# A change to a kernel

A Trainium2 kernel in Tile for eight cores. Each change is traced through the code before it is run; then its result is given, and at the end why.

## The inputs

From the reference program:

~~~python
kernel_name = 'mk_hybrid_d1_jaxref_r8_f5436a'
~~~

The reference program's inputs, by name, type and shape, before any split over the cores:

~~~text
L0_attn_a_x: bfloat16 [1, 2048, 256]
L0_attn_a_w_q: bfloat16 [256, 256]
L0_attn_a_w_k: bfloat16 [256, 256]
L0_attn_a_w_v: bfloat16 [256, 256]
L0_attn_a_w_o: bfloat16 [256, 256]
L0_attn_b_weight_qkv: bfloat16 [768, 256]
L0_attn_b_weight_out: bfloat16 [256, 256]
L0_ffn_SU_ug: bfloat16 [256]
L0_ffn_SU_dp: bfloat16 [1024]
L0_ffn_Wscale_ug: bfloat16 [2048]
L0_ffn_Wscale_dp: bfloat16 [256]
L0_ffn_W_up: bfloat16 [1024, 256]
L0_ffn_W_gate: bfloat16 [1024, 256]
L0_ffn_W_down: bfloat16 [256, 1024]
~~~

## The kernel

This version passes the check below.

~~~python
import numpy as np
import ml_dtypes
from contextlib import ExitStack
import concourse.bass as bass
import concourse.tile as tile
from concourse import mybir
bf = mybir.dt.bfloat16
f32 = mybir.dt.float32
ACT = mybir.ActivationFunctionType
OP = mybir.AluOpType
ET = mybir.EngineType
ALL = ("core_a", "core_b", "hbm")
GROUPS = [list(range(8))]
EPS = 1e-5
SMAX = 78.0
KW = 544
def input_shard_spec():
    return {
        "L0_ffn_W_up": (ALL, None),
        "L0_ffn_W_gate": (ALL, None),
        "L0_ffn_W_down": (ALL, None),
        "L0_ffn_Wscale_dp": (ALL,),
        "L0_attn_b_weight_out": (ALL, None),
    }
def _hadamard(n):
    h = np.array([[1.0]])
    while h.shape[0] < n:
        h = np.block([[h, h], [h, -h]])
    return h
def kernel(tc, ins, outs):
    nc = tc.nc
    out = outs[0]
    x = ins["L0_attn_a_x"]
    b16 = ml_dtypes.bfloat16
    ctab_np = np.zeros((128, 384 + 64 + 128), np.float32)
    ctab_np[:, 448:576] = np.kron(np.eye(8), np.ones((16, 16)))
    ctab_np[:, 0:128] = np.eye(128)
    ctab_np[:, 128:256] = _hadamard(128)
    ctab_np[:, 256:384] = -_hadamard(128)
    for r in range(2):
        for i in range(16):
            ctab_np[64 * r + i, 384 + np.arange(4) * 16 + i] = 1.0
    ctab = nc.inline_tensor(ctab_np.astype(b16), name="ctab")
    h8_np = np.einsum("ab,po->pbao", _hadamard(8), np.eye(32) / 32).reshape(32, 2048)
    h8tab = nc.inline_tensor(h8_np.astype(b16), name="h8tab")
    m4_np = np.stack([((np.arange(128) // 16) % 4 == m) * 1.0 for m in range(4)], 1).astype(np.float32)
    eyetab = nc.inline_tensor(np.eye(128, dtype=np.float32), name="eyetab")
    m4tab = nc.inline_tensor(m4_np, name="m4tab")
    kktab = nc.inline_tensor(np.arange(1024, dtype=np.float32)[None, :], name="kktab")
    qtok_np = (8 * np.arange(128)[None, :, None] + np.arange(8)[:, None, None]).astype(np.float32)
    qtab = nc.inline_tensor(qtok_np, name="qtab")
    mt_np = np.zeros((8, 128, 128), np.float32)
    for c in range(8):
        for r in range(2):
            for i in range(16):
                mt_np[c, 64 * r + i, :] = np.where(8 * i + c - np.arange(128) >= 0, 0.0, -30000.0)
    mtab = nc.inline_tensor(mt_np.astype(b16), name="mtab")
    pid = nc.sync.partition_id()
    with ExitStack() as st:
        cp = st.enter_context(tc.sbuf_pool(name="cp", bufs=1))
        wp = st.enter_context(tc.sbuf_pool(name="wp", bufs=3))
        pps = st.enter_context(tc.psum_pool(name="pps", bufs=2))
        ppa = st.enter_context(tc.psum_pool(name="ppa", bufs=1))
        ppm = st.enter_context(tc.psum_pool(name="ppm", bufs=1))
        turn = [0, None]
        def mm_tile(shape, dtype=f32):
            turn[0] ^= 1
            return ppm.tile(shape, dtype, name="mm", tag="mm%d" % (turn[0] if turn[1] is None else turn[1]))
        ct = cp.tile([128, 576], bf, name="ct")
        m4 = cp.tile([128, 4], f32, name="m4")
        mT = cp.tile([128, 128], bf, name="mT")
        xo = cp.tile([128, 2, 256], bf, name="xo")
        xa_ = cp.tile([128, 256], bf, name="xa_")
        xr = cp.tile([128, 256], bf, name="xr")
        xs = [cp.tile([128, 256], bf, name="x%d" % g) for g in range(2)]
        wq = cp.tile([128, 2, 256], bf, name="wq")
        wk = cp.tile([128, 2, 256], bf, name="wk")
        wv = cp.tile([128, 2, 256], bf, name="wv")
        wo = cp.tile([128, 2, 256], bf, name="wo")
        def wview(name):
            return ins[name].rearrange("(c p) f -> p c f", p=128)
        def chunk_view(lo):
            return x[0, lo:lo + 1024, :].rearrange("(e p) d -> e p d", p=128)[bass.ds(pid, 1), :, :].rearrange("e p d -> p (e d)")
        nc.scalar.dma_start(out=xs[0][:], in_=x[0, 0:128, :])
        xov = x[0].rearrange("(h i e) d -> i h e d", h=2, e=8)
        nc.sync.dma_start(out=xo[:], in_=xov[:, :, bass.ds(pid, 1), :].rearrange("i h e d -> i h (e d)"))
        nc.scalar.dma_start(out=ct[:], in_=ctab[:, :])
        nc.sync.dma_start(out=xa_[:], in_=chunk_view(0))
        nc.scalar.dma_start(out=wk[:], in_=wview("L0_attn_a_w_k"))
        nc.sync.dma_start(out=wq[:], in_=wview("L0_attn_a_w_q"))
        nc.scalar.dma_start(out=wv[:], in_=wview("L0_attn_a_w_v"))
        nc.sync.dma_start(out=mT[:], in_=mtab[bass.ds(pid, 1), :, :].rearrange("e p f -> p (e f)"))
        nc.sync.dma_start(out=xs[1][:], in_=x[0, 128:256, :])
        nc.sync.dma_start(out=xr[:], in_=chunk_view(1024))
        wu = cp.tile([128, 2, 256], bf, name="wu")
        wd = cp.tile([32, 1024], bf, name="wd")
        wob = cp.tile([32, 256], bf, name="wob")
        h8 = cp.tile([32, 2048], bf, name="h8")
        wvb = cp.tile([128, 2, 256], bf, name="wvb")
        wsc = cp.tile([128, 2], bf, name="wsc")
        wsd = cp.tile([32, 1], bf, name="wsd")
        su = cp.tile([128, 2], bf, name="su")
        sdp = cp.tile([128, 8], bf, name="sdp")
        nc.gpsimd.dma_start(out=m4[:], in_=m4tab[:, :])
        eye32 = cp.tile([128, 128], f32, name="eye32")
        nc.sync.dma_start(out=wu[:, 0, :], in_=ins["L0_ffn_W_up"][:, :])
        nc.sync.dma_start(out=wu[:, 1, :], in_=ins["L0_ffn_W_gate"][:, :])
        nc.sync.dma_start(out=wd[:], in_=ins["L0_ffn_W_down"][:, :])
        nc.sync.dma_start(out=h8[:], in_=h8tab[:, :])
        nc.sync.dma_start(out=wob[:], in_=ins["L0_attn_b_weight_out"][:, :])
        nc.sync.dma_start(out=wvb[:], in_=ins["L0_attn_b_weight_qkv"].rearrange("(t c p) e -> t p c e", t=3, p=128)[2])
        with nc.allow_non_contiguous_dma(reason="small scale vectors"):
            nc.sync.dma_start(out=wsc[:], in_=ins["L0_ffn_Wscale_ug"].rearrange("(g c p) -> p g c", g=2, c=8)[:, :, bass.ds(pid, 1)].rearrange("p g c -> p (g c)"))
            nc.sync.dma_start(out=wsd[:], in_=ins["L0_ffn_Wscale_dp"].rearrange("(p f) -> p f", f=1))
            nc.sync.dma_start(out=su[:], in_=ins["L0_ffn_SU_ug"].rearrange("(c p) -> p c", p=128))
            nc.sync.dma_start(out=sdp[:], in_=ins["L0_ffn_SU_dp"].rearrange("(c p) -> p c", p=128))
        nc.sync.dma_start(out=wo[:], in_=wview("L0_attn_a_w_o"))
        nc.sync.dma_start(out=eye32[:], in_=eyetab[:, :])
        ident = ct[:, 0:128]
        Hm = ct[:, 128:256]
        Hn = ct[:, 256:384]
        same_head = ct[:, 448:576]
        irep = ct[:, 384:448].rearrange("p (m q) -> p m q", m=4)
        nhalf = cp.tile([128, 4], f32, name="nhalf")
        warm = cp.tile([128, 512], bf, name="warm")
        every = cp.tile([128, 8, 832], bf, name="every")
        kvl = [cp.tile([128, KW], bf, name="kv%d" % j) for j in range(2)]
        kvs = [cp.tile([128, KW], bf, name="kvs%d" % j) for j in range(2)]
        kvr = [cp.tile([128, 8 * KW], bf, name="kvr%d" % j) for j in range(2)]
        qm = [[cp.tile([128, 4, 128], bf, name="qm%d%d" % (h, g)) for g in range(2)] for h in range(2)]
        OW = [264, 256]
        og = [cp.tile([128, 8, OW[b]], bf, name="og%d" % b) for b in range(2)]
        bmax = cp.tile([128, 4], f32, name="bmax")
        rr = cp.tile([128, 2], f32, name="rr")
        sr = cp.tile([128, 2, 128], bf, name="sr")
        qs, qy, ql = ([cp.tile([128, 2, 128], bf, name="%s%d" % (n, h)) for h in range(2)] for n in ("qs", "qy", "ql"))
        def kv_of(j):
            return (kvl[j], 0) if j < 2 else (kvr[j // 8], (j % 8) * KW)
        def kt(j, r, hg):
            t, o = kv_of(j)
            return t[64 * r:64 * r + 64, o + hg * 128:o + (hg + 1) * 128]
        def vaug(j, h):
            t, o = kv_of(j)
            return t[:, o + 256 + 17 * h:o + 288 + 17 * h]
        cols = [0]
        def mm(o, **kw):
            cols[0] += int(np.prod(o.shape[1:]))
            nc.tensor.matmul(o, **kw)
        def tr(o, i, idn):
            cols[0] += 128
            nc.tensor.transpose(o, i, idn)
        def ln_stats(src, mv):
            s6 = wp.tile([128, 6], f32, name="s6")
            nc.vector.bn_stats(s6[:], src)
            nc.vector.bn_aggr(mv, s6[:])
        def ln_rstd(mv, rs, n):
            ve = wp.tile([128, 4], f32, name="ve")
            nc.gpsimd.tensor_scalar(ve[:, 0:n], mv[:, 0:n, 1], EPS, 1.0, op0=OP.add, op1=OP.mult)
            nc.gpsimd.tensor_tensor(rs[:, 0:n], ve[:, 0:n], nhalf[:, 0:n], op=OP.pow)
        def norm_dve(dst, src, mv, rs, i):
            nc.vector.tensor_scalar(dst, src, mv[:, i, 0:1], rs[:, i:i + 1], op0=OP.subtract, op1=OP.mult)
        def transposes(src):
            pt = mm_tile([128, 2, 128], bf)
            for c in range(2):
                tr(pt[:, c, :], src[:, c * 128:(c + 1) * 128], ident)
            return pt
        def kv_mm(xnT, pk, pv):
            for hg in range(2):
                for c in range(2):
                    mm(pk[:, hg * 128:(hg + 1) * 128], lhsT=wk[:, c, hg * 128:(hg + 1) * 128], rhs=xnT[:, c, :], start=(c == 0), stop=(c == 1))
            for c in range(2):
                mm(pv, lhsT=xnT[:, c, :], rhs=wv[:, c, :], start=(c == 0), stop=(c == 1))
        acc = [ppa.tile([128, 4, 128], f32, name="acc%d" % b, tag="acc%d" % b) for b in range(2)]
        first = [[True] * 4, [True] * 4]
        def make_sets(b, j):
            n = 128 - max(0, 16 * (j - 8 * b))
            return [(b, j, (0,)), (b, j, (1,))] if n > 64 else [(b, j, (0, 1))]
        def emit_scores(s):
            b, j, hgs = s
            jd = j - 8 * b
            q0 = max(0, 16 * jd)
            n = 128 - q0
            ps = pps.tile([128, 2, 512], f32, name="ps", tag="ps")
            for hi, hg in enumerate(hgs):
                ov = [ps[:, r, hi * 4 * n:(hi + 1) * 4 * n].rearrange("p (m q) -> p m q", m=4) for r in range(2)]
                for r in range(2):
                    nc.tensor.matmul(ov[r], lhsT=kt(j, r, hg), rhs=qm[b][hg][64 * r:64 * r + 64, :, q0:128], start=True, stop=(jd < 0))
                if jd >= 0:
                    for r in range(2):
                        nc.tensor.matmul(ov[r][:, :, 0:16], lhsT=mT[64 * r:64 * r + 64, :], rhs=irep[64 * r:64 * r + 64, :, :], start=False, stop=True)
            w = len(hgs) * 4 * n
            pt = wp.tile([128, 2, 512], bf, name="pt", tag="pt", bufs=4)
            nc.scalar.activation(pt[:, :, 0:w], ps[:, :, 0:w], ACT.Exp)
            return pt
        def emit_pv(s, pt, last):
            b, j, hgs = s
            q0 = max(0, 16 * (j - 8 * b))
            n = 128 - q0
            for hi, hg in enumerate(hgs):
                for r in range(2):
                    for m in range(4):
                        h = hg * 8 + r * 4 + m
                        o = (hi * 4 + m) * n
                        nc.tensor.matmul(acc[b][32 * m:32 * m + 32, hg * 2 + r, q0:128], lhsT=vaug(j, h), rhs=pt[:, r, o:o + n],
                                         start=first[b][m], stop=last, skip_group_check=True, tile_position=(0, 32 * m))
                        first[b][m] = False
        def fill(s, n):
            b, j, hgs = s
            hg = hgs[-1]
            while n > 0:
                w = 2 if n > 128 else 1
                n -= 256
                nc.tensor.matmul(acc[b][0:32, hg * 2:hg * 2 + w, :], lhsT=warm[:, 0:32], rhs=warm[:, 0:w * 128], start=False, stop=False,
                                 skip_group_check=True, tile_position=(0, 0))
        done = set()
        xnk = {}
        def ones(dst):
            nc.gpsimd.memset(dst[:, 256:528].rearrange("p (h a) -> p h a", a=17)[:, :, 16:17], 1.0)
            nc.gpsimd.memset(dst[:, 528:KW], 1.0)
        def src_of(j):
            return {"a": xa_, "r": xr, 0: xs[0], 1: xs[1]}[j][:]
        def act_mean(src, nm):
            junk = wp.tile([128, 256], bf, name="junk")
            nc.scalar.activation(junk[:], src, ACT.Copy, scale=-1.0 / 256, accum_out=nm)
        def act_var(src, nm, ss):
            junk = wp.tile([128, 256], bf, name="junk")
            nc.scalar.activation(junk[:], src, ACT.Square, bias=nm, accum_out=ss)
        def rstd_ss(ss, rs):
            ve = wp.tile([128, 1], f32, name="ves")
            nc.gpsimd.tensor_scalar(ve[:], ss, 1.0 / 256, EPS, op0=OP.mult, op1=OP.add)
            nc.gpsimd.tensor_tensor(rs, ve[:], nhalf[:, 0:1], op=OP.pow)
        def norm_nm(eng, dst, src, nm, rs):
            eng.tensor_scalar(dst, src, nm, rs, op0=OP.add, op1=OP.mult)
        def chunk_T(j):
            pt = transposes(xnk[j])
            xnT = wp.tile([128, 2, 128], bf, name="xnTk")
            nc.vector.tensor_copy(xnT[:], pt[:])
            xnk[j] = xnT
        def v_evac(eng, dst, pk):
            eng(dst[:, 256:528].rearrange("p (h a) -> p h a", a=17)[:, :, 0:16], pk[:, 256:512].rearrange("p (h a) -> p h a", a=16))
        def chunk_KV(j, act=False):
            dst = {"a": kvs[0], "r": kvs[1], 1: kvl[1]}[j]
            if act:
                pk = pps.tile([128, 512], f32, name="ps", tag="ps")
            else:
                pk = mm_tile([128, 512])
            kv_mm(xnk[j], pk[:, 0:256], pk[:, 256:512])
            ev = (lambda o, i: nc.scalar.activation(o, i, ACT.Copy)) if act else nc.vector.tensor_copy
            ev(dst[:, 0:256], pk[:, 0:256])
            v_evac(ev, dst, pk)
            done.add(j)
        def bcast(dst, src):
            with tc.collective(replica_groups=GROUPS, shared_outs=[dst], sems=1) as cc:
                (recv,) = cc.sems
                inc = cc.remote_dma_broadcast_einops(dst, src, remote_sem=recv, repeat="R p f -> S p R f")
                cc.wait_inc(recv, inc, acquire=[dst])
        def share_kv(i):
            bcast(kvr[i][:].rearrange("p (r f) -> p r f", r=8), kvs[i][:])
            done.update(range(max(2, 8 * i), 8 * i + 8))
        def q_ln(h):
            mv = wp.tile([128, 1, 2], f32, name="mvq")
            rs = wp.tile([128, 1], f32, name="rsq")
            ln_stats(xo[:, h, :], mv[:, 0, :])
            ln_rstd(mv, rs, 1)
            return mv, rs
        def q_bound(h, g, yb):
            mm(yb[:, g, :], lhsT=sr[:, g, :], rhs=qy[h][:, g, :], start=True, stop=True, skip_group_check=True)
        def q_limit(h, g, yb):
            nc.vector.scalar_tensor_tensor(ql[h][:, g, :], yb[:, g, :], SMAX * SMAX / 256, qs[h][:, g, :], op0=OP.is_le, op1=OP.mult)
        def q_variants(h, g, ms):
            for m in ms:
                nc.vector.tensor_scalar(qm[h][g][:, m, :], ql[h][:, g, :], m4[:, m:m + 1], None, op0=OP.mult)
        def q_flag():
            for h in range(2):
                yb = mm_tile([128, 2, 128])
                for g in range(2):
                    q_bound(h, g, yb)
                nc.vector.tensor_reduce(bmax[:, 2 * h:2 * h + 2], yb[:], axis=mybir.AxisListType.X, op=OP.max)
        def q_mm(xnT, outs_):
            for hg in range(2):
                for c in range(2):
                    mm(outs_[hg], lhsT=wq[:, c, hg * 128:(hg + 1) * 128], rhs=xnT[:, c, :], start=(c == 0), stop=(c == 1))
        def gen_weights():
            wsh = cp.tile([128, 832], bf, name="wsh")
            dg = wp.tile([128, 2, 128], bf, name="dg")
            wscf = wp.tile([128, 2], f32, name="wscf")
            suf = wp.tile([128, 2], f32, name="suf")
            wsdf = wp.tile([32, 1], f32, name="wsdf")
            dgd = wp.tile([32, 2048], bf, name="dgd")
            nc.vector.tensor_copy(wscf[:], wsc[:])
            nc.vector.tensor_scalar(suf[:], su[:], 1.0 / 16, None, op0=OP.mult)
            nc.vector.tensor_copy(wsdf[:], wsd[:])
            for g in range(2):
                nc.vector.tensor_scalar(dg[:, g, :], ident, wscf[:, g:g + 1], None, op0=OP.mult)
            yield
            nc.vector.tensor_scalar(dgd[:], h8[:], wsdf[:, 0:1], None, op0=OP.mult)
            pt = mm_tile([128, 2, 2, 128])
            for g in range(2):
                for hf in range(2):
                    mm(pt[:, g, hf, :], lhsT=wu[:, g, hf * 128:(hf + 1) * 128], rhs=dg[:, g, :], start=True, stop=True)
            T = wp.tile([128, 2, 2, 128], bf, name="Tug")
            nc.vector.tensor_copy(T[:], pt[:])
            yield
            ph = mm_tile([128, 2, 2, 128])
            for hf in range(2):
                mm(ph[:, :, hf, :], lhsT=Hm, rhs=T[:, :, 0, :], start=True, stop=False)
                mm(ph[:, :, hf, :], lhsT=(Hm if hf == 0 else Hn), rhs=T[:, :, 1, :], start=False, stop=True)
            wug = wsh[:, 0:512].rearrange("p (g h i) -> p g h i", g=2, h=2)
            for hf in range(2):
                nc.vector.tensor_scalar(wug[:, :, hf, :], ph[:, :, hf, :], suf[:, hf:hf + 1], None, op0=OP.mult)
            yield
            pd = mm_tile([128, 8, 32])
            for bb in range(8):
                mm(pd[:], lhsT=wd[:, bb * 128:(bb + 1) * 128], rhs=dgd[:, bb * 256:(bb + 1) * 256], start=(bb == 0), stop=(bb == 7))
            cur = wp.tile([128, 8, 32], bf, name="bf0")
            nc.vector.tensor_copy(cur[:], pd[:])
            yield
            pw = mm_tile([128, 2, 32])
            for c in range(2):
                mm(pw[:, c, :], lhsT=wob[:, c * 128:(c + 1) * 128], rhs=ident[0:32, 0:32], start=True, stop=True)
            wobT = wp.tile([128, 2, 32], bf, name="wobT")
            nc.vector.tensor_copy(wobT[:], pw[:])
            yield
            pw2 = mm_tile([128, 2, 32])
            for eh in range(2):
                for c in range(2):
                    mm(pw2[:, eh, :], lhsT=wvb[:, c, eh * 128:(eh + 1) * 128], rhs=wobT[:, c, :], start=(c == 0), stop=(c == 1))
            nc.vector.tensor_copy(wsh[:, 768:832].rearrange("p (a o) -> p a o", a=2), pw2[:])
            yield
            pd2 = mm_tile([128, 8, 32])
            mm(pd2[:], lhsT=Hm, rhs=cur[:], start=True, stop=True)
            nc.vector.tensor_tensor(wsh[:, 512:768].rearrange("p (a o) -> p a o", a=8), pd2[:], sdp[:, :, None].broadcast_to([128, 8, 32]), op=OP.mult)
            yield
            bcast(every[:], wsh[:])
            done.add("w")
            yield
            q_flag()
        ftile = [None]
        def keep(t2, n):
            if t2:
                for _ in range(n):
                    mm(ftile[0][:], lhsT=warm[:, 0:128], rhs=warm[:], start=True, stop=True)
        def lnT(src, t2, n, scale=True):
            mv = wp.tile([128, 1, 2], f32, name="mvt")
            rs = wp.tile([128, 1], f32, name="rst")
            ln_stats(src, mv[:, 0, :])
            keep(t2, n)
            ln_rstd(mv, rs, 1)
            yield
            xn = wp.tile([128, 256], bf, name="xnt")
            if scale:
                norm_dve(xn[:], src, mv, rs, 0)
            else:
                nc.vector.tensor_scalar(xn[:], src, mv[:, 0, 0:1], None, op0=OP.subtract)
                xb = wp.tile([128, 256], f32, name="xb")
                nc.vector.tensor_copy(xb[:], src)
                rs = (rs, xb)
            yield
            pt = transposes(xn)
            xT = wp.tile([128, 2, 128], bf, name="xTt")
            nc.vector.tensor_copy(xT[:], pt[:])
            keep(t2, 1)
            yield
            return xT, rs
        def gu(pg, pu, u0, w, xT):
            for o, base in ((pg, 256), (pu, 0)):
                for i in range(w):
                    for c in range(2):
                        mm(o[:, i, :], lhsT=every[:, u0 + i, base + c * 128:base + (c + 1) * 128], rhs=xT[:, c, :], start=(c == 0), stop=(c == 1))
        def ffn(src, py, first, t2, n):
            xT, _ = yield from lnT(src, t2, n)
            a = wp.tile([128, 8, 128], bf, name="a_ffn")
            def down(i):
                mm(py, lhsT=a[:, i, :], rhs=every[:, :, 512 + i * 32:512 + (i + 1) * 32], start=(first and i == 0), stop=(i == 7), skip_group_check=True)
            if not t2:
                for u in range(2):
                    pg, pu = mm_tile([128, 4, 128]), mm_tile([128, 4, 128])
                    gu(pg, pu, u * 4, 4, xT)
                    th = wp.tile([128, 4, 128], f32, name="th")
                    sg = wp.tile([128, 4, 128], f32, name="sg")
                    nc.scalar.activation(th[:], pg[:], ACT.Tanh, scale=0.5)
                    yield
                    nc.vector.scalar_tensor_tensor(sg[:], th[:], 1.0, pg[:], op0=OP.add, op1=OP.mult)
                    nc.vector.scalar_tensor_tensor(a[:, u * 4:u * 4 + 4, :], sg[:], 0.5, pu[:], op0=OP.mult, op1=OP.mult)
                    yield
                for i in range(8):
                    down(i)
            else:
                for u0, w in ((0, 2), (2, 2), (4, 2), (6, 1), (7, 1)):
                    if u0 == 4:
                        ps = ppa.tile([128, 2, 2, 128], f32, name="gu", tag="acc1")
                    else:
                        ps = pps.tile([128, 2, 2, 128], f32, name="ps", tag="ps")
                    pg, pu = ps[:, 0, 0:w, :], ps[:, 1, 0:w, :]
                    gu(pg, pu, u0, w, xT)
                    sg = wp.tile([128, 2, 128], bf, name="sgs")
                    nc.scalar.activation(sg[:, 0:w, :], pg, ACT.Silu)
                    nc.vector.tensor_tensor(a[:, u0:u0 + w, :], sg[:, 0:w, :], pu, op=OP.mult)
                for i in range(8):
                    down(i)
            yield
        def residual(b):
            res = ppa.tile([128, 256], f32, name="res", tag="acc0")
            mm(res[:], lhsT=ident, rhs=xo[:, b, :], start=True, stop=False, skip_group_check=True)
            return res
        def attn_out(b, t2):
            oc = wp.tile([128, 4, 128], bf, name="oc")
            if t2:
                for s in range(2):
                    nc.scalar.activation(oc[:, 2 * s:2 * s + 2, :], acc[b][:, 2 * s:2 * s + 2, :], ACT.Copy)
                nc.scalar.activation(nhalf[:, 3:4], nhalf[:, 2:3], ACT.Silu)
                turn[1] = 1
                ftile[0] = ppm.tile([128, 512], f32, name="fill", tag="mm0")
                keep(t2, 1)
            else:
                nc.vector.tensor_copy(oc[:], acc[b][:])
            yield
            res = residual(b)
            pt = mm_tile([128, 16, 32], bf)
            for s in range(4):
                tr(pt[:, 4 * s:4 * s + 4, :].rearrange("p a b -> p (a b)"), oc[:, s, :], ident)
            rec = wp.tile([128, 16], f32, name="rec")
            nc.vector.reciprocal(rec[:], pt[:, :, 16])
            on = wp.tile([128, 256], bf, name="on")
            nc.vector.tensor_tensor(on[:].rearrange("p (h d) -> p h d", d=16), pt[:, :, 0:16], rec[:, :, None].broadcast_to([128, 16, 16]), op=OP.mult)
            keep(t2, 2)
            yield
            return on, res
        def gen_tail(b, on=None):
            t2 = b == 1 and on is None
            res = None
            if on is None:
                on, res = yield from attn_out(b, t2)
            if res is None:
                res = residual(b)
            pt = transposes(on)
            onT = wp.tile([128, 2, 128], bf, name="onT")
            nc.vector.tensor_copy(onT[:], pt[:])
            keep(t2, 1)
            yield
            for c in range(2):
                mm(res[:], lhsT=onT[:, c, :], rhs=wo[:, c, :], start=False, stop=(c == 1), skip_group_check=True)
            yield
            yield from ffn(res[:], res[:], False, t2, 6)
            xT, (rs, xb) = yield from lnT(res[:], t2, 3, scale=False)
            py = mm_tile([128, 256])
            for c in range(2):
                mm(py[:], lhsT=xT[:, c, :], rhs=every[:, :, 768 + c * 32:768 + (c + 1) * 32], start=(c == 0), stop=(c == 1))
            xc = wp.tile([128, 256], f32, name="xc")
            nc.vector.scalar_tensor_tensor(xc[:], py[:], rs[:, 0:1], xb[:], op0=OP.mult, op1=OP.add)
            yield
            py = ppa.tile([128, 256], f32, name="py", tag="acc0")
            yield from ffn(xc[:], py[:], True, t2, 7)
            xd = wp.tile([128, OW[b]], bf, name="xd%d" % b)
            nc.vector.tensor_tensor(xd[:, 0:256], py[:], xc[:], op=OP.add)
            if b == 0:
                nc.vector.tensor_reduce(xd[:, 256:257], bmax[:], axis=mybir.AxisListType.X, op=OP.max)
                nc.vector.memset(xd[:, 257:264], 0.0)
            bcast(og[b][:], xd[:])
            nc.sync.dma_start(out=out[0].rearrange("(h i e) d -> h i e d", h=2, e=8)[b], in_=og[b][:, :, 0:256])
        with tc.manual_schedule(engines={ET.PE, ET.Activation, ET.DVE, ET.Pool}):
            nc.vector.memset(warm[:], 0.0)
            nc.gpsimd.memset(nhalf[:], -0.5)
            for j in range(2):
                ones(kvl[j])
                ones(kvs[j])
            def warmup(n):
                for _ in range(n):
                    nc.tensor.matmul(acc[1][:].rearrange("p a b -> p (a b)"), lhsT=warm[:, 0:128], rhs=warm[:], start=True, stop=True)
            one = lambda n: wp.tile([128, 1], f32, name=n)
            nm, ss, rs = ({j: cp.tile([128, 1], f32, name="%s_%s" % (n, j)) for j in ("q1", "a", 1, "r")} for n in ("nm", "ss", "rs"))
            xn0 = wp.tile([128, 256], bf, name="xn0")
            xq = [wp.tile([128, 256], bf, name="xq%d" % h) for h in range(2)]
            xT0 = wp.tile([128, 2, 128], bf, name="xT0")
            xTq = [wp.tile([128, 2, 128], bf, name="xTq%d" % h) for h in range(2)]
            for j in ("a", 1, "r"):
                xnk[j] = cp.tile([128, 256], bf, name="xnk_%s" % j)
            ybs = [acc[0], acc[1]]
            mv0, rs0 = wp.tile([128, 1, 2], f32, name="mv0"), one("rs0")
            warmup(7)
            ln_stats(src_of(0), mv0[:, 0, :])
            ln_rstd(mv0, rs0, 1)
            mq0, rq0 = q_ln(0)
            norm_dve(xn0[:], src_of(0), mv0, rs0, 0)
            pg = mm_tile([128, 2, 128])
            for g in range(2):
                for c in range(2):
                    mm(pg[:, g, :], lhsT=wk[:, c, g * 128:(g + 1) * 128], rhs=wk[:, c, g * 128:(g + 1) * 128], start=(c == 0), stop=(c == 1))
            ga = wp.tile([128, 2, 128], bf, name="ga")
            gj = wp.tile([128, 2, 128], bf, name="gj")
            act_mean(xo[:, 1, :], nm["q1"][:])
            nc.scalar.activation(ga[:], pg[:], ACT.Abs)
            act_var(xo[:, 1, :], nm["q1"][:], ss["q1"][:])
            rstd_ss(ss["q1"][:], rs["q1"][:])
            for g in range(2):
                nc.vector.scalar_tensor_tensor(gj[:, g, :], ga[:, g, :], 1.0, same_head, op0=OP.mult, op1=OP.mult, accum_out=rr[:, g:g + 1])
            warmup(2)
            pt0 = transposes(xn0)
            norm_dve(xq[0][:], xo[:, 0, :], mq0, rq0, 0)
            nc.vector.tensor_copy(xT0[:], pt0[:])
            act_mean(src_of("a"), nm["a"][:])
            act_var(src_of("a"), nm["a"][:], ss["a"][:])
            rstd_ss(ss["a"][:], rs["a"][:])
            norm_nm(nc.gpsimd, xnk["a"][:], src_of("a"), nm["a"][:], rs["a"][:])
            ptq = transposes(xq[0])
            pkv = pps.tile([128, 2, 512], f32, name="ps", tag="ps")
            kv_mm(xT0, pkv[:, 0, 0:256], pkv[:, 1, 0:256])
            nc.scalar.activation(kvl[0][:, 0:256], pkv[:, 0, 0:256], ACT.Copy)
            nc.scalar.activation(kvl[0][:, 256:528].rearrange("p (h a) -> p h a", a=17)[:, :, 0:16], pkv[:, 1, 0:256].rearrange("p (h a) -> p h a", a=16), ACT.Copy)
            nc.vector.tensor_copy(xTq[0][:], ptq[:])
            norm_nm(nc.vector, xq[1][:], xo[:, 1, :], nm["q1"][:], rs["q1"][:])
            for g in range(2):
                nc.vector.tensor_scalar(sr[:, g, :], same_head, rr[:, g:g + 1], None, op0=OP.mult)
            qp = mm_tile([128, 2, 128])
            q_mm(xTq[0], [qp[:, hg, :] for hg in range(2)])
            ptq = transposes(xq[1])
            nc.vector.tensor_scalar(qs[0][:], qp[:], 0.25, None, op0=OP.mult)
            nc.vector.tensor_tensor(qy[0][:], qs[0][:], qs[0][:], op=OP.mult)
            act_mean(src_of(1), nm[1][:])
            act_var(src_of(1), nm[1][:], ss[1][:])
            rstd_ss(ss[1][:], rs[1][:])
            norm_nm(nc.gpsimd, xnk[1][:], src_of(1), nm[1][:], rs[1][:])
            nc.vector.tensor_copy(xTq[1][:], ptq[:])
            warmup(1)
            pta = pps.tile([128, 2, 128], bf, name="ps", tag="ps")
            for c in range(2):
                tr(pta[:, c, :], xnk["a"][:, c * 128:(c + 1) * 128], ident)
            xnk["a"] = wp.tile([128, 2, 128], bf, name="xnTk")
            nc.scalar.activation(xnk["a"][:], pta[:], ACT.Copy)
            for g in range(2):
                q_bound(0, g, ybs[0])
            q_limit(0, 0, ybs[0])
            q_variants(0, 0, (0, 1, 2))
            nc.scalar.activation(qm[0][0][:, 3, :], ql[0][:, 0, :], ACT.Copy, scale=m4[:, 3:4])
            qp = mm_tile([128, 2, 128])
            q_mm(xTq[1], [qp[:, hg, :] for hg in range(2)])
            nc.scalar.activation(qs[1][:], qp[:], ACT.Copy, scale=0.25)
            nc.gpsimd.tensor_tensor(qy[1][:], qs[1][:], qs[1][:], op=OP.mult)
            chunk_KV("a", act=True)
            share_kv(0)
            q_limit(0, 1, ybs[0])
            q_variants(0, 1, range(4))
            done.update((0, "q0", "q1"))
            order = [(0, 0), (1, 0), (0, 1), (1, 1), (0, 2), (0, 3), (0, 4), (0, 5), (0, 6), (0, 7)]
            order += [(1, j) for j in range(2, 16)]
            sets = [s for o in order for s in make_sets(*o)]
            assert len(sets) % 2 == 0
            lastset = {b: max(i for i, s in enumerate(sets) if s[0] == b) for b in range(2)}
            pts = {}
            def scores(i):
                if i < len(sets):
                    assert {sets[i][1], "q%d" % sets[i][0]} <= done, sets[i]
                    pts[i] = emit_scores(sets[i])
            scores(0)
            chunk_T(1)
            for g in range(2):
                q_bound(1, g, ybs[1])
            scores(1)
            for g in range(2):
                q_limit(1, g, ybs[1])
                q_variants(1, g, range(4))
            chunk_KV(1)
            mvr = wp.tile([128, 1, 2], f32, name="mvr")
            ln_stats(src_of("r"), mvr[:, 0, :])
            ln_rstd(mvr, rs["r"], 1)
            norm_dve(xnk["r"][:], src_of("r"), mvr, rs["r"], 0)
            weights, tail0 = gen_weights(), gen_tail(0)
            for k in range(len(sets) // 2):
                i = 2 * k
                scores(i + 2)
                if i > lastset[0]:
                    next(tail0, None)
                scores(i + 3)
                cols[0] = 0
                for t in (i, i + 1):
                    emit_pv(sets[t], pts.pop(t), t == lastset[sets[t][0]])
                if k == 0:
                    chunk_T("r")
                elif k == 1:
                    chunk_KV("r")
                    share_kv(1)
                else:
                    next(weights, None)
                if i + 1 >= lastset[0]:
                    next(tail0, None)
                if i + 1 != lastset[sets[i + 1][0]]:
                    fill(sets[i + 1], (1024 if k < 3 else 384) - cols[0])
            print("tail0 steps left", sum(1 for _ in tail0))
            for _ in gen_tail(1):
                pass
            fl = cp.tile([128, 1], f32, name="fl")
            nc.vector.tensor_reduce(fl[:], og[0][:, :, 256], axis=mybir.AxisListType.X, op=OP.max)
            fls = cp.tile([128, 1], f32, name="fls")
            nc.vector.tensor_scalar(fls[:], fl[:], SMAX * SMAX / 256 * 0.98, None, op0=OP.is_gt)
            turn[1] = None
            pf = mm_tile([1, 128])
            nc.tensor.matmul(pf[:], lhsT=fls[:], rhs=eye32[:], start=True, stop=True)
            fl1 = cp.tile([1, 1], mybir.dt.int32, name="fl1")
            nc.vector.tensor_reduce(fl1[:], pf[:], axis=mybir.AxisListType.X, op=OP.max)
            redo = nc.values_load(fl1[0:1, 0:1], min_val=0, max_val=1)
        with tc.If(redo > 0):
            kk = cp.tile([128, 1024], f32, name="kk")
            nc.sync.dma_start(out=kk[:], in_=kktab[:, :].broadcast_to([128, 1024]))
            qt = cp.tile([128, 1], f32, name="qt")
            nc.sync.dma_start(out=qt[:], in_=qtab[bass.ds(pid, 1), :, :].rearrange("e p f -> p (e f)"))
            neg = cp.tile([128, 1024], f32, name="neg")
            nc.vector.tensor_scalar(neg[:], kk[:], qt[:], -1e30, op0=OP.is_gt, op1=OP.mult)
            for b in range(2):
                mv = wp.tile([128, 1, 2], f32, name="mvf")
                rs = wp.tile([128, 1], f32, name="rsf")
                ln_stats(xo[:, b, :], mv[:, 0, :])
                ln_rstd(mv, rs, 1)
                xn = wp.tile([128, 256], bf, name="xnf")
                norm_dve(xn[:], xo[:, b, :], mv, rs, 0)
                pt = transposes(xn)
                xT = wp.tile([128, 2, 128], bf, name="xTf")
                nc.vector.tensor_copy(xT[:], pt[:])
                qp = mm_tile([128, 2, 128])
                q_mm(xT, [qp[:, hg, :] for hg in range(2)])
                qf = wp.tile([128, 2, 128], bf, name="qf")
                nc.vector.tensor_scalar(qf[:], qp[:], 0.25, None, op0=OP.mult)
                on = cp.tile([128, 256], bf, name="onf%d" % b)
                nk = 8 * (b + 1)
                for h in range(16):
                    hg, r, m = h // 8, (h // 4) % 2, h % 4
                    qh = wp.tile([128, 128], bf, name="qh")
                    nc.vector.tensor_scalar(qh[:], qf[:, hg, :], m4[:, m:m + 1], None, op0=OP.mult)
                    ss = wp.tile([128, 2048], f32, name="ss", bufs=2)
                    for g in range(b + 1):
                        ps = pps.tile([128, 1024], f32, name="ps", tag="ps")
                        for j in range(8):
                            nc.tensor.matmul(ps[:, j * 128:(j + 1) * 128], lhsT=qh[64 * r:64 * r + 64, :], rhs=kt(8 * g + j, r, hg), start=True, stop=True)
                        if g == b:
                            nc.vector.tensor_tensor(ss[:, g * 1024:(g + 1) * 1024], ps[:], neg[:], op=OP.add)
                        else:
                            nc.vector.tensor_copy(ss[:, 0:1024], ps[:])
                    mx = wp.tile([128, 2], f32, name="mx")
                    nc.vector.tensor_reduce(mx[:, 0:1], ss[:, 0:nk * 128], axis=mybir.AxisListType.X, op=OP.max)
                    nc.vector.tensor_scalar(mx[:, 1:2], mx[:, 0:1], -1.0, None, op0=OP.mult)
                    pe = wp.tile([128, 2048], bf, name="pe", bufs=2)
                    nc.scalar.activation(pe[:, 0:nk * 128], ss[:, 0:nk * 128], ACT.Exp, bias=mx[:, 1:2])
                    po = ppa.tile([128, 17], f32, name="po", tag="acc1")
                    for g in range(b + 1):
                        pt = mm_tile([128, 8, 128], bf)
                        for j in range(8):
                            o = (8 * g + j) * 128
                            nc.tensor.transpose(pt[:, j, :], pe[:, o:o + 128], ident)
                        pT = wp.tile([128, 8, 128], bf, name="pT", bufs=2)
                        nc.vector.tensor_copy(pT[:], pt[:])
                        for j in range(8):
                            nc.tensor.matmul(po[:], lhsT=pT[:, j, :], rhs=vaug(8 * g + j, h)[:, 0:17], start=(g == 0 and j == 0), stop=(g == b and j == 7))
                    rc = wp.tile([128, 1], f32, name="rc")
                    nc.vector.reciprocal(rc[:], po[:, 16:17])
                    nc.vector.tensor_scalar(on[:, 16 * h:16 * h + 16], po[:, 0:16], rc[:], None, op0=OP.mult)
                for _ in gen_tail(b, on):
                    pass
~~~

## The check

Each version is built for the chip and then run in the instruction-level simulator with its race detector on. The run must end, and the outputs must be finite and agree with the reference within bounds. A version can fail by a data race, a semaphore race, a deadlock, NaN or inf, wrong values, a read of memory that it has not written, or a refusal by the build. The simulator fills memory that was never written with NaN and refuses most reads of bytes that still belong to an earlier tile. Tile gives a tile its slot at its first write; tiles of one tag take their slots in the order in which the code first writes them, while other ready work may be reordered; a deadlock over slots is found when the kernel is built. The race detector takes semaphore waits and drains, with what follows from them, as order. Queue order serves between TensorE's matmuls and transposes, except in the row-tile case below; on another engine it does not order a compute instruction's write after an earlier compute instruction's read, whatever the distance. It also counts as data races, when nothing orders them, two engines on one PSUM bank and 32-partition quadrant, reads included; two matmuls from different row tiles of one tiling mode into one bank and quadrant; and two Pool instructions in which different Q7 cores both read or both write the same 16 partitions, the cores being counted from each operand's start partition. A wait on an engine's compute instruction covers its earlier compute instructions. Most reads of SBUF or PSUM bytes last written under another tensor's name are refused, padding included.

## Change 1, to the kernel above

~~~diff
--- before.py
+++ after.py
@@ -574,12 +574,12 @@
                 cols[0] = 0
                 for t in (i, i + 1):
                     emit_pv(sets[t], pts.pop(t), t == lastset[sets[t][0]])
-                if k == 0:
+                if k == 5:
                     chunk_T("r")
-                elif k == 1:
+                elif k == 6:
                     chunk_KV("r")
                     share_kv(1)
-                else:
+                elif k > 0:
                     next(weights, None)
                 if i + 1 >= lastset[0]:
                     next(tail0, None)
~~~

### Trace

1. The one hunk alters the dispatch in the `k` loop.
   - `chunk_T("r")` moves from k=0 to k=5. It touches one `mm` PSUM tile and `xnTk`.
   - `chunk_KV("r")` with `share_kv(1)` moves from k=1 to k=6. They touch one `mm` tile, `kvs[1]`, `kvr[1]` and a broadcast with its semaphore.
   - `next(weights, None)` now runs for every k above 0 except 5 and 6. It touches `mm0`/`mm1`, `wsh`, `every` and `bmax`.

2. Set numbering, from `make_sets`:
   - Block 0 gives two sets each for j=0..3 (n=128, 112, 96, 80) and one each for j=4..7 (n=64 and below).
   - Block 1 gives two sets each for j=0..11 and one each for j=12..15.
   - In `order`: (0,0) is 0,1; (1,0) is 2,3; (0,1) is 4,5; (1,1) is 6,7; (0,2) is 8,9; (0,3) is 10,11; (0,4)..(0,7) are 12..15; (1,2) starts at 16; (1,8) is 28,29.
   - The total is 40, so k runs 0..19, and `lastset[0]` is 15.

3. Is `kvr[1]` filled in time? Set 28 is emitted by `scores(i + 2)` at k=13. `done.update(range(max(2, 8 * i), 8 * i + 8))` adds 8..15 at k=6, so the assertion holds. The emission also precedes the reads of `kvr[1]` in `kt` and `vaug`, and Tile sees that dependency. `xnk["r"]` is normalised before the loop. This place closes.

4. Weight steps: the generator has eight yields and then `q_flag()`.
   - Before: k=2..9 run steps 1..8 and k=10 runs step 9, `q_flag`.
   - After: k=1..4 run steps 1..4; k=7, 8, 9, 10 run steps 5, 6, 7, 8; k=11 runs step 9.
   - Step 8, `bcast(every[:], wsh[:])`, thus falls at k=10.

5. Tail steps: `i + 1 >= lastset[0]` first holds at k=7 (i+1=15), giving step 1. From k=8 there are two steps per trip, one before `emit_pv` and one after the weights. So k=8 runs 2,3; k=9 runs 4,5; k=10 runs 6,7; k=11 runs 8,9.
   - With `t2` false, steps 1 and 2 are `attn_out`, 3 is `onT`, 4 the `wo` matmuls, 5..7 `lnT`.
   - Step 8 allocates `pg, pu = mm_tile(...), mm_tile(...)`, runs `gu`, then `ACT.Tanh`, and yields.
   - Step 9 holds the two `scalar_tensor_tensor` lines reading `pg` and `pu`.

6. Is `every` read before its broadcast is written? Step 8 of the tail is in k=11 and the broadcast is in k=10, so code order is kept. `bmax` is read only at the end of the tail, well after k=11. Both close.

7. Who holds `mm0` and `mm1` while `q_flag` runs? `ppm` has `bufs=1`, and `mm_tile` alternates `mm0` and `mm1` while `turn[1]` is None. At k=11 the code order is: step 8 takes both tags for `pg` and `pu`; later `next(weights, None)` runs `q_flag`; only then does step 9 read `pg` and `pu`. Whichever tag `yb` for h=0 draws, its slot belongs to `pg` or `pu`.

8. Following the waits:
   - On TensorE, the first `q_bound` matmul into `yb` needs the slot, which is released only after every accessor of its holder, including a step 9 read on VectorE.
   - On VectorE, `nc.vector.tensor_reduce(bmax[:, 2 * h:2 * h + 2], yb[:], ...)` comes before step 9 and waits for that matmul.
   - `tc.manual_schedule(engines={ET.PE, ET.Activation, ET.DVE, ET.Pool})` lists DVE, so its code order stands. The Trainium skill's PSUM page also states that VectorE's queue is strict FIFO, so step 9 cannot pass the waiting reduce in hardware.
   - The cycle is matmul, then step 9 read, then reduce, then matmul.

9. Did the earlier placement have the same overlap? There, `q_flag` at k=10 stood between tail step 6 (`norm_dve`, no PSUM tile) and step 7, whose transpose tile is evacuated within the step. No `mm` tile was live across it. The two-trip gap costs the weights one net trip, which moves `q_flag` into the interval from step 8 to step 9.

10. Other places: weight steps 5, 6, 7 at k=7..9 and `chunk_T`/`chunk_KV` at k=5, 6 each write and evacuate their `mm` tile within one step. Tail steps 2, 3 and 7 do likewise. No further tile of these tags spans a yield there.

11. Weighing: the late key/value share and the late weights are ordered by code. The slot cycle at k=11 is fixed by the emission order and does not depend on timing. The forecast is a deadlock over the `mm` slots, found when the kernel is built. The remaining doubt is whether the builder holds VectorE's listed order as strictly as `manual_schedule` reads.

Verdict before the run: it deadlocks (chance of passing: 6 in 100).

### Result

The version deadlocked.

~~~text
concourse.bass_interp.DeadlockException: Deadlock detected!
Tile mm_916 (needed by I-917, InstMatmult from kernel.py::148) is waiting for a slot of tag 'mm0' of pool 'ppm' (bufs=1); all of that tag's slots are held by mm_874.
If the tiles on a line above must be live at the same time, raise bufs= for their tag or give some of them another tag.
Core 0, ins I-918, InstMatmult from kernel.py::148 deadlocked waiting for instruction I-917, InstMatmult from kernel.py::148 to start in instruction I-918
Core 0, ins I-919, InstTensorReduce from kernel.py::278 deadlocked waiting for instruction I-917, InstMatmult from kernel.py::148 to complete in instruction I-919
Core 0, ins I-919, InstTensorReduce from kernel.py::278 deadlocked waiting for instruction I-918, InstMatmult from kernel.py::148 to complete in instruction I-919
Core 0, ins I-921, InstMatmult from kernel.py::148 deadlocked waiting for instruction I-918, InstMatmult from kernel.py::148 to start in instruction I-921
Core 0, ins I-923, InstTensorReduce from kernel.py::278 deadlocked waiting for instruction I-919, InstTensorReduce from kernel.py::278 to start in instruction I-923
Core 0, ins I-924, InstTensorScalarPtr from kernel.py::383 deadlocked waiting for instruction I-923, InstTensorReduce from kernel.py::278 to start in instruction I-924
Core 0, ins I-925, InstTensorScalarPtr from kernel.py::384 deadlocked waiting for instruction I-924,
~~~

## Trying a fix

Steps 7 and 8 found it: `mm_916` is `yb` of `q_flag`, the holder `mm_874` is `pg` or `pu`, I-919 is the reduce. The message is cut after I-924. `q_flag` can leave the interval between tail steps 8 and 9; joining it to weight step 8 restores its old place.

~~~diff
--- before.py
+++ after.py
@@ -334,5 +334,4 @@
             bcast(every[:], wsh[:])
             done.add("w")
-            yield
             q_flag()
         ftile = [None]
~~~

Without that `yield`, `q_flag` runs at k=10, after tail step 6 and before step 7, where no `mm` tile is live. At k=11 `next(weights, None)` only ends, so `pg` and `pu` reach step 9 undisturbed. The broadcasts keep their order, `kvr[1]` is shared at k=6 for k=13, and `bmax` is written before its read. The small remaining risk is a fault in the later sharing that the deadlock hid. Chance of passing: 92 in 100.

The patched version passed the check.

The run confirms that joining `q_flag()` to weight step 8 cures the deadlock and shows no second fault; the patched version was not run on a chip. "At k=11 `next(weights, None)` only ends" is off: the generator ends at k=10, and the later call finds it ended. The patch gives up the separate trip for `q_flag()`. Calling it before the loop, once `qy` and `sr` are written, would be another place; that was not tried.

## Why change 1 failed

The rule comes from the message and from the issue order that `tc.manual_schedule` fixes: a tile keeps its single slot until its last reader has run, so neither an instruction that needs that slot for a new tile nor one that waits for such an instruction may stand ahead of that reader on an engine in fixed order. Here, at k=11, the reduce I-919 of `q_flag()` waits for matmuls into `yb`, the first of which needs the slot of `mm_874`, and stands on VectorE ahead of the reads in tail step 9 that would free it. In the passing kernel `q_flag()` ran at k=10, between tail steps 6 and 7, with no `mm` tile live.

On a chip. The build stops while the instructions are being ordered, so no program exists and nothing reaches a chip.

The trace in hindsight. Steps 7 and 8 decided it and hold. One aside is false: step 9 gives tail step 6 "no PSUM tile", but its `norm_dve` reads `res`, a PSUM tile of tag `acc0`. It draws no `mm` tile, so that step's conclusion stands. The recount agrees on 40 sets, `lastset[0]` 15 and eight yields before `q_flag()`. The result settles the doubt left in step 11: the listed VectorE order was held. It also shows the tag left open in step 7 to be `mm0`. The patched version bears out step 9's account of the earlier placement.

To carry over. When a change moves one generator's steps against another's and both draw tiles from single-buffer tags, tabulate the steps per trip. Check that, while a tile is held across a yield, the other generator puts nothing that needs a new tile of the same tag, or waits for one, ahead of the holder's last reader on an engine in fixed order.
